# A change to a kernel

A Trainium2 kernel in Tile for eight cores. Each change is traced through the code before it is run; then its result is given, and at the end why.

## The reference

~~~python
import numpy as np
import jax
import jax.numpy as jnp
def _softmax(x, axis=-1):
    return jax.nn.softmax(x, axis=axis)
def _gelu(x):
    return jax.nn.gelu(x, approximate=True)
def _silu(x):
    return jax.nn.silu(x)
def _sigmoid(x):
    return jax.nn.sigmoid(x)
def _layernorm(x, axis=-1, eps=1e-05):
    m = jnp.mean(x, axis=axis, keepdims=True)
    v = jnp.var(x, axis=axis, keepdims=True)
    return (x - m) / jnp.sqrt(v + eps)
def _scatter_add(tgt, idx, src, axis=0):
    return tgt.at[idx].add(src)
def _segment_sum(src, seg, n):
    return jax.ops.segment_sum(src, seg, n)
kernel_name = 'mk_conv_seq_d2_conv_nchw512_r4_6c5825'
def setup_float32(seed: int=0):
    np.random.seed(seed)
    _w = jnp.asarray
    def _rec_inputs():
        import jax
        import jax.numpy as jnp
        _gk = jax.random.key(0)
        x = -0.0003929 + 0.9999 * jax.random.normal(jax.random.fold_in(_gk, 1), (32, 128, 32, 32), jnp.float32)
        return x
    x = _rec_inputs()
    def _L0_conv_setup():
        import jax, jax.numpy as jnp
        import numpy as np
        GROUPS = 32
        EPS = 1e-05
        def _group_norm(x, w, b):
            B, C, H, W = x.shape
            xg = x.reshape(B, GROUPS, C // GROUPS, H, W)
            mean = xg.mean(axis=(2, 3, 4), keepdims=True)
            var = xg.var(axis=(2, 3, 4), keepdims=True)
            xg = (xg - mean) * jax.lax.rsqrt(var + EPS)
            return xg.reshape(B, C, H, W) * w[None, :, None, None] + b[None, :, None, None]
        key = jax.random.key(0)
        ks = jax.random.split(key, 7)
        B, C, H, W = (32, 128, 32, 32)
        x = jax.random.normal(ks[0], (B, C, H, W), dtype=jnp.float32)
        gn_w = jnp.ones((C,), dtype=jnp.float32)
        gn_b = jnp.zeros((C,), dtype=jnp.float32)
        qkv_w = jax.random.normal(ks[1], (3 * C, C), dtype=jnp.float32) * C ** (-0.5)
        qkv_b = jax.random.normal(ks[2], (3 * C,), dtype=jnp.float32) * 0.02
        proj_w = jax.random.normal(ks[3], (C, C), dtype=jnp.float32) * C ** (-0.5)
        proj_b = jax.random.normal(ks[4], (C,), dtype=jnp.float32) * 0.02
        return {'x': x, 'gn_w': gn_w, 'gn_b': gn_b, 'qkv_w': qkv_w, 'qkv_b': qkv_b, 'proj_w': proj_w, 'proj_b': proj_b}
    _L0_conv_all = _L0_conv_setup()
    _L0_conv_in = {k: v for k, v in _L0_conv_all.items() if k in ('gn_w', 'gn_b', 'qkv_w', 'qkv_b', 'proj_w', 'proj_b')}
    del _L0_conv_all
    def _L1_conv_setup():
        import jax, jax.numpy as jnp
        import numpy as np
        B, C, H, W = (4, 128, 16, 16)
        CQK = C // 8
        key = jax.random.key(0)
        ks = jax.random.split(key, 8)
        s = 0.05
        return {'x': jax.random.normal(ks[0], (B, C, H, W), dtype=jnp.float32), 'Wq': jax.random.normal(ks[1], (CQK, C), dtype=jnp.float32) * s, 'bq': jax.random.normal(ks[2], (CQK,), dtype=jnp.float32) * s, 'Wk': jax.random.normal(ks[3], (CQK, C), dtype=jnp.float32) * s, 'bk': jax.random.normal(ks[4], (CQK,), dtype=jnp.float32) * s, 'Wv': jax.random.normal(ks[5], (C, C), dtype=jnp.float32) * s, 'bv': jax.random.normal(ks[6], (C,), dtype=jnp.float32) * s, 'gamma': jax.random.normal(ks[7], (1,), dtype=jnp.float32)}
    _L1_conv_all = _L1_conv_setup()
    _L1_conv_in = {k: v for k, v in _L1_conv_all.items() if k in ('Wq', 'bq', 'Wk', 'bk', 'Wv', 'bv', 'gamma')}
    del _L1_conv_all
    return {'x': x, 'L0_conv_gn_w': _L0_conv_in['gn_w'], 'L0_conv_gn_b': _L0_conv_in['gn_b'], 'L0_conv_qkv_w': _L0_conv_in['qkv_w'], 'L0_conv_qkv_b': _L0_conv_in['qkv_b'], 'L0_conv_proj_w': _L0_conv_in['proj_w'], 'L0_conv_proj_b': _L0_conv_in['proj_b'], 'L1_conv_Wq': _L1_conv_in['Wq'], 'L1_conv_bq': _L1_conv_in['bq'], 'L1_conv_Wk': _L1_conv_in['Wk'], 'L1_conv_bk': _L1_conv_in['bk'], 'L1_conv_Wv': _L1_conv_in['Wv'], 'L1_conv_bv': _L1_conv_in['bv'], 'L1_conv_gamma': _L1_conv_in['gamma']}
def reference_float32(x, L0_conv_gn_w, L0_conv_gn_b, L0_conv_qkv_w, L0_conv_qkv_b, L0_conv_proj_w, L0_conv_proj_b, L1_conv_Wq, L1_conv_bq, L1_conv_Wk, L1_conv_bk, L1_conv_Wv, L1_conv_bv, L1_conv_gamma):
    import jax
    import jax.numpy as jnp
    def _L0_conv_ref(x, gn_w, gn_b, qkv_w, qkv_b, proj_w, proj_b):
        import jax, jax.numpy as jnp
        import numpy as np
        GROUPS = 32
        EPS = 1e-05
        def _group_norm(x, w, b):
            B, C, H, W = x.shape
            xg = x.reshape(B, GROUPS, C // GROUPS, H, W)
            mean = xg.mean(axis=(2, 3, 4), keepdims=True)
            var = xg.var(axis=(2, 3, 4), keepdims=True)
            xg = (xg - mean) * jax.lax.rsqrt(var + EPS)
            return xg.reshape(B, C, H, W) * w[None, :, None, None] + b[None, :, None, None]
        B, C, H, W = x.shape
        h = _group_norm(x, gn_w, gn_b).reshape(B, C, H * W)
        qkv = jnp.einsum('oc,bcn->bon', qkv_w, h) + qkv_b[None, :, None]
        q, k, v = jnp.split(qkv, 3, axis=1)
        scale = C ** (-0.5)
        attn = jax.nn.softmax(jnp.einsum('bcn,bcm->bnm', q, k) * scale, axis=-1)
        h = jnp.einsum('bcm,bnm->bcn', v, attn)
        h = jnp.einsum('oc,bcn->bon', proj_w, h) + proj_b[None, :, None]
        return x + h.reshape(B, C, H, W)
    def _L1_conv_ref(x, Wq, bq, Wk, bk, Wv, bv, gamma):
        import jax, jax.numpy as jnp
        import numpy as np
        B, C, H, W = (4, 128, 16, 16)
        CQK = C // 8
        b, c, h, w = x.shape
        hw = h * w
        q = jnp.einsum('bchw,dc->bdhw', x, Wq) + bq[None, :, None, None]
        k = jnp.einsum('bchw,dc->bdhw', x, Wk) + bk[None, :, None, None]
        v = jnp.einsum('bchw,dc->bdhw', x, Wv) + bv[None, :, None, None]
        q = q.reshape(b, -1, hw)
        k = k.reshape(b, -1, hw)
        v = v.reshape(b, -1, hw)
        attn = jax.nn.softmax(jnp.einsum('bdi,bdj->bij', q, k), axis=-1)
        out = jnp.einsum('bcj,bij->bci', v, attn).reshape(b, c, h, w)
        return gamma[0] * out + x
    def _gn(v, G=32, eps=1e-05):
        B_, C_, H_, W_ = v.shape
        g = v.reshape(B_, G, C_ // G, H_, W_)
        m = jnp.mean(g, axis=(2, 3, 4), keepdims=True)
        s = jnp.var(g, axis=(2, 3, 4), keepdims=True)
        return ((g - m) / jnp.sqrt(s + eps)).reshape(v.shape)
    def _ln_c(v, eps=1e-06):
        m = jnp.mean(v, axis=1, keepdims=True)
        s = jnp.var(v, axis=1, keepdims=True)
        return (v - m) / jnp.sqrt(s + eps)
    def _ln_t(v, eps=1e-05):
        m = jnp.mean(v, axis=-1, keepdims=True)
        s = jnp.var(v, axis=-1, keepdims=True)
        return (v - m) / jnp.sqrt(s + eps)
    def _to_tokens(v):
        B_, C_, H_, W_ = v.shape
        return v.reshape(B_, C_, H_ * W_).transpose(0, 2, 1)
    def _from_tokens(t, like):
        B_, C_, H_, W_ = like.shape
        return t.transpose(0, 2, 1).reshape(B_, C_, H_, W_)
    x = _L0_conv_ref(x, L0_conv_gn_w, L0_conv_gn_b, L0_conv_qkv_w, L0_conv_qkv_b, L0_conv_proj_w, L0_conv_proj_b)
    x = _L1_conv_ref(x, L1_conv_Wq, L1_conv_bq, L1_conv_Wk, L1_conv_bk, L1_conv_Wv, L1_conv_bv, L1_conv_gamma)
    return x
_drawn_inputs = setup_float32
def setup_float32(seed=0):
    import zlib
    import numpy as np
    out = dict(_drawn_inputs(seed))
    spreads = {'L0_conv_gn_w': (1.0, 0.2), 'L0_conv_gn_b': (0.0, 0.1)}
    factors = {'L0_conv_proj_b': 2.794,
     'L1_conv_Wq': 8.0,
     'L1_conv_bq': 8.0,
     'L1_conv_Wk': 8.0,
     'L1_conv_bk': 8.0,
     'L1_conv_Wv': 8.0,
     'L1_conv_bv': 8.0}
    for name, (base, spread) in spreads.items():
        noise = np.random.default_rng([zlib.crc32(name.encode()), seed]).standard_normal(out[name].shape)
        drawn = base * np.exp(spread * noise) if base else spread * noise
        out[name] = jnp.asarray(drawn.astype(out[name].dtype))
    for name, factor in factors.items():
        out[name] = (out[name] * factor).astype(out[name].dtype)
    return out
def setup_inputs():
    return {k: jnp.asarray(v).astype(jnp.bfloat16) for k, v in setup_float32(0).items()}
def reference(**inputs):
    out = reference_float32(**{k: v.astype(jnp.float32) for k, v in inputs.items()})
    return jax.tree.map(lambda v: v.astype(jnp.bfloat16), out)
~~~

## The kernel

This version passes the check below.

~~~python
from concourse import mybir
import concourse.bass as bass
from concourse.masks import make_identity
from concourse.libnrt import PhysicalAddress
from concourse.replica_groups import get_dma_mask_from_physical, logical_to_physical_core_id
BF = mybir.dt.bfloat16
F32 = mybir.dt.float32
FR = mybir.dt.float32r
ACTF = mybir.ActivationFunctionType
OP = mybir.AluOpType
AX = mybir.AxisListType
NB = 4
N = 1024
C = 128
HN = 512
SAFE_LO, SAFE_HI = 1e-30, 1e30
BANKS = {"ex": 3, "sm": 3}
PRI = (0, 3, 1, 40, 6, 8)
SCALE = float(C) ** -0.5
def input_shard_spec():
    return {}
def col(ap):
    return ap.unsqueeze(1)
class Schedule:
    LAT = 0.2
    def __init__(self, slots):
        self.ops = []
        self.slots = slots
    def op(self, eng, deps, emit, prio, alloc=None, release=(), lat=None, k32=0):
        o = dict(eng=eng, deps=[d for d in deps if d is not None], emit=emit, prio=prio, alloc=alloc,
                 release=list(release), lat=lat, k32=k32, end=None, start=None)
        self.ops.append(o)
        return o
    def run(self):
        engines = sorted({e for o in self.ops for e in o["eng"]})
        free = {e: 0.0 for e in engines}
        queue = {p: [0.0] * k for p, k in self.slots.items()}
        head = {p: 0 for p in self.slots}
        waiting = list(self.ops)
        order = []
        now = 0.0
        lanes = 0.0
        burst = 0
        was32 = False
        while waiting:
            best = None
            nxt = float("inf")
            for o in waiting:
                if any(d["end"] is None for d in o["deps"]):
                    continue
                t0 = max([0.0] + [d["end"] + (self.LAT if d["lat"] is None else d["lat"]) for d in o["deps"]])
                if o["alloc"]:
                    q = queue[o["alloc"]][head[o["alloc"]] % self.slots[o["alloc"]]]
                    if q is None:
                        continue
                    t0 = max(t0, q)
                for e in o["eng"]:
                    t = max(t0, free[e])
                    if t <= now:
                        p = o["prio"]
                        if e == "PE" and was32 and o["k32"] and burst + o["k32"] <= 4:
                            p -= 1000
                        if best is None or p < best[0]:
                            best = (p, o, e)
                    else:
                        nxt = min(nxt, t)
            if best is None:
                assert nxt < float("inf"), "no work can start"
                now = nxt
                continue
            _, o, e = best
            dur = o["eng"][e]
            o["start"] = now
            end = now + dur
            if e == "PE":
                if o["k32"]:
                    if was32 and burst + o["k32"] <= 4:
                        burst += o["k32"]
                        end = max(lanes, now + dur)
                        free[e] = now + 0.03
                    else:
                        begin = max(now + (0 if was32 else 0.1), lanes if was32 else 0)
                        end = begin + dur
                        burst = o["k32"]
                        free[e] = begin + 0.03
                    lanes = end
                    was32 = True
                else:
                    if was32:
                        end = max(lanes, now) + 0.1 + dur
                    was32 = False
                    free[e] = end
            else:
                free[e] = end
            o["end"] = end
            if o["alloc"]:
                p = o["alloc"]
                o["slot"] = head[p] % self.slots[p]
                queue[p][o["slot"]] = None
                head[p] += 1
            for r in o["release"]:
                r["left"] = r.get("left", r.get("users", 1)) - 1
                if r["left"] == 0:
                    queue[r["alloc"]][r["slot"]] = end + self.LAT
            waiting.remove(o)
            order.append((o, e))
        return order
def kernel(tc, ins, outs):
    nc = tc.nc
    ins = {k: v[tuple(slice(None) for _ in v.shape)] for k, v in ins.items()}
    out = outs[0][:, :, :, :]
    x_in = ins["x"].rearrange("b c h w -> c b (h w)")
    out_all = out.rearrange("b c h w -> c b (h w)")
    out_v = out.rearrange("(r b) c h w -> b c r (h w)", r=8)
    from contextlib import ExitStack
    with ExitStack() as es:
        cst = es.enter_context(tc.sbuf_pool(name="cst", bufs=1))
        inner = es.enter_context(ExitStack())
        wk = inner.enter_context(tc.sbuf_pool(name="wk", bufs=2))
        pp = inner.enter_context(tc.sbuf_pool(name="pp", bufs=2))
        big = inner.enter_context(tc.psum_pool(name="big", bufs=BANKS["ex"]))
        mxp = inner.enter_context(tc.psum_pool(name="mxp", bufs=1))
        sml = inner.enter_context(tc.psum_pool(name="sml", bufs=BANKS["sm"]))
        xs = []
        for b in range(NB):
            t = cst.tile([C, N], BF, name=f"x{b}")
            xs.append(t)
        for arm in tc.SwitchCoreId([mybir.EngineType.SP], n=128):
            r0 = arm.logical % 8 * NB
            for b in range(NB):
                nc.sync.dma_start(out=xs[b][:], in_=x_in[:, r0 + b, :])
        w3 = cst.tile([C, 3, C], BF, name="w3")
        nc.scalar.dma_start(out=w3[:], in_=ins["L0_conv_qkv_w"].rearrange("(t p) c -> p t c", p=C))
        pw = cst.tile([C, C], BF, name="pw")
        nc.sync.dma_start(out=pw[:], in_=ins["L0_conv_proj_w"])
        vecs = cst.tile([C, 8], BF, name="vecs")
        nc.scalar.dma_start(out=vecs[:, 0:1], in_=col(ins["L0_conv_gn_w"]))
        nc.scalar.dma_start(out=vecs[:, 1:2], in_=col(ins["L0_conv_gn_b"]))
        nc.scalar.dma_start(out=vecs[:, 2:5], in_=ins["L0_conv_qkv_b"].rearrange("(t p) -> p t", p=C))
        nc.gpsimd.dma_start(out=vecs[:, 5:6], in_=col(ins["L0_conv_proj_b"]))
        nc.gpsimd.dma_start(out=vecs[:, 6:7], in_=col(ins["L1_conv_bv"]))
        nc.gpsimd.dma_start(out=vecs[:, 7:8], in_=ins["L1_conv_gamma"].unsqueeze(1).to_broadcast([C, 1]))
        wqk = cst.tile([16, 2, C], BF, name="wqk")
        nc.sync.dma_start(out=wqk[:, 0, :], in_=ins["L1_conv_Wq"])
        nc.sync.dma_start(out=wqk[:, 1, :], in_=ins["L1_conv_Wk"])
        wv1 = cst.tile([C, C], BF, name="wv1")
        nc.sync.dma_start(out=wv1[:], in_=ins["L1_conv_Wv"])
        bqk = cst.tile([C, 2], BF, name="bqk")
        nc.gpsimd.memset(bqk[:], 0.0)
        for i, nm in enumerate(("L1_conv_bq", "L1_conv_bk")):
            for j in range(4):
                nc.gpsimd.dma_start(out=bqk[32 * j + 1:32 * j + 17, i:i + 1], in_=col(ins[nm]))
        identf = cst.tile([C, C], F32, name="identf")
        make_identity(nc, identf[:])
        ident = cst.tile([C, C], BF, name="ident")
        nc.vector.tensor_copy(ident[:], identf[:])
        g4 = cst.tile([C, 32, 4], F32, name="g4")
        nc.gpsimd.memset(g4[:], 0.25)
        nc.gpsimd.affine_select(out=g4[:], in_=g4[:], compare_op=OP.is_ge, fill=0.0, base=0,
                                pattern=[[-4, 32], [0, 4]], channel_multiplier=1)
        nc.gpsimd.affine_select(out=g4[:], in_=g4[:], compare_op=OP.is_ge, fill=0.0, base=3,
                                pattern=[[4, 32], [0, 4]], channel_multiplier=-1)
        vf = cst.tile([C, 8], F32, name="vf")
        nc.vector.tensor_copy(vf[:], vecs[:])
        bqkf = cst.tile([C, 2], F32, name="bqkf")
        nc.vector.tensor_copy(bqkf[:], bqk[:])
        for j in range(4):
            nc.vector.memset(bqkf[32 * j:32 * j + 1, 1:2], 1.0)
        mhalf = cst.tile([C, NB], F32, name="mhalf")
        nc.gpsimd.memset(mhalf[:], -0.5)
        def affine(tiles, pool, psum, pname):
            k = len(tiles)
            ms, sq, gm, ve, rs, aa, bb = (pool.tile([C, NB, 2] if n in ("ms", "gm") else [C, NB], F32, name=n, bufs=1)
                                          for n in ("ms", "sq", "gm", "ve", "rs", "aa", "bb"))
            gp = []
            def stats(i):
                st = pool.tile([C, 2, 6], F32, name="st")
                for hh in range(2):
                    nc.vector.bn_stats(st[:, hh, :], tiles[i][:, hh * HN:(hh + 1) * HN])
                nc.vector.bn_aggr(ms[:, i, :], st[:])
            def square():
                nc.vector.tensor_mul(sq[:, :k], ms[:, :k, 0], ms[:, :k, 0])
                nc.vector.tensor_add(ms[:, :k, 1], ms[:, :k, 1], sq[:, :k])
            def group():
                gp.append(psum.tile([C, 512], F32, name=pname))
                nc.tensor.matmul(gp[0][:, 0:2 * k], g4[:].rearrange("p a b -> p (a b)"),
                                 ms[:, :k, :].rearrange("p a b -> p (a b)"), start=True, stop=True)
            def variance():
                nc.vector.tensor_copy(gm[:, :k, :], gp[0][:, 0:2 * k].rearrange("p (a b) -> p a b", b=2))
                nc.vector.tensor_mul(sq[:, :k], gm[:, :k, 0], gm[:, :k, 0])
                nc.vector.scalar_tensor_tensor(ve[:, :k], gm[:, :k, 1], 1e-5, sq[:, :k], OP.add, OP.subtract)
            def root():
                nc.gpsimd.tensor_tensor(rs[:, :k], ve[:, :k], mhalf[:, :k], OP.pow)
            def coefs():
                nc.vector.tensor_scalar(aa[:, :k], rs[:, :k], vf[:, 0:1], None, OP.mult)
                nc.vector.tensor_mul(bb[:, :k], gm[:, :k, 0], aa[:, :k])
                nc.vector.tensor_scalar(bb[:, :k], bb[:, :k], -1.0, vf[:, 1:2], OP.mult, OP.add)
            return stats, square, group, variance, root, coefs, aa, bb
        def affine_now(tiles, pool, psum, pname):
            stats, square, group, variance, root, coefs, aa, bb = affine(tiles, pool, psum, pname)
            for i in range(len(tiles)):
                stats(i)
            for f in (square, group, variance, root, coefs):
                f()
            return aa, bb
        hs = [cst.tile([C, N], BF, name=f"h{b}") for b in range(NB)]
        aa, bb = affine_now(xs[0:1], wk, sml, "sm")
        nc.vector.tensor_scalar(hs[0][:], xs[0][:], aa[:, 0:1], bb[:, 0:1], OP.mult, OP.add)
        p0 = sml.tile([C, 512], F32, name="sm")
        nc.tensor.matmul(p0[:, 0:128], w3[:, 0, :], w3[:, 1, :], start=True, stop=True)
        nc.tensor.matmul(p0[:, 128:129], w3[:, 1, :], vecs[:, 2:3], start=True, stop=True)
        a0 = cst.tile([C, C], BF, name="a0")
        nc.vector.tensor_scalar(a0[:], p0[:, 0:128], SCALE, None, OP.mult)
        u0 = cst.tile([C, 1], F32, name="u0")
        nc.vector.tensor_scalar(u0[:], p0[:, 128:129], SCALE, None, OP.mult)
        pT = sml.tile([C, 512], BF, name="sm")
        nc.tensor.transpose(pT[:, 0:128], pw[:], ident[:])
        nc.tensor.transpose(pT[:, 128:256], wv1[:], ident[:])
        nc.tensor.transpose(pT[:, 256:272], wqk[:, 0, :], ident[0:16, 0:16])
        nc.tensor.transpose(pT[:, 272:288], wqk[:, 1, :], ident[0:16, 0:16])
        pwT = cst.tile([C, C], BF, name="pwT")
        nc.vector.tensor_copy(pwT[:], pT[:, 0:128])
        wv1T = cst.tile([C, C], FR, name="wv1T")
        nc.vector.tensor_scalar(wv1T[:], pT[:, 128:256], vf[:, 7:8], None, OP.mult)
        wq4 = cst.tile([C, 4, 32], FR, name="wq4")
        wk4 = cst.tile([C, 4, 32], FR, name="wk4")
        zer = cst.tile([C, C], F32, name="zer")
        nc.gpsimd.memset(zer[:], 0.0)
        for w4, o in ((wq4, 256), (wk4, 272)):
            nc.vector.tensor_copy(w4[:].rearrange("p a b -> p (a b)"), zer[:])
            nc.vector.tensor_copy(w4[:, :, 1:17], pT[:, o:o + 16].unsqueeze(1).to_broadcast([C, 4, 16]))
        p1 = sml.tile([C, 512], F32, name="sm")
        nc.tensor.matmul(p1[:, 0:128], w3[:, 2, :], pwT[:], start=True, stop=True)
        nc.tensor.matmul(p1[:, 128:129], pwT[:], vecs[:, 4:5], start=True, stop=True)
        w2 = cst.tile([C, C], BF, name="w2")
        nc.vector.tensor_copy(w2[:], p1[:, 0:128])
        pbv = cst.tile([C, 1], F32, name="pbv")
        nc.vector.tensor_add(pbv[:], p1[:, 128:129], vf[:, 5:6])
        gbv = cst.tile([C, 1], F32, name="gbv")
        nc.vector.tensor_mul(gbv[:], vf[:, 6:7], vf[:, 7:8])
        vts = [cst.tile([C, 8, C + 1], BF, name=f"vt{i}") for i in range(8)]
        for t in vts:
            nc.gpsimd.memset(t[:, :, C:C + 1], 1.0)
        x1s = [wk.tile([C, N], FR, name="x1", bufs=NB) for b in range(NB)]
        fins = xs
        rls = cst.tile([C, 2, NB, 8], F32, name="rls")
        wq4f = wq4[:].rearrange("p a b -> p (a b)")
        wk4f = wk4[:].rearrange("p a b -> p (a b)")
        fl = cst.tile([1, 8], F32, name="fl")
        nc.vector.memset(fl[:], float(NB * N))
        okc = cst.tile([C, 2], F32, name="okc")
        ok = cst.tile([C, 2, NB * 8], F32, name="ok")
        onec = cst.tile([C, 1], F32, name="onec")
        nc.vector.memset(onec[:], 1.0)
        def safe_rows():
            r0 = rls[:, 0, :, :].rearrange("p a b -> p (a b)")
            nc.vector.tensor_scalar(ok[:, 0, :], r0, SAFE_LO, None, OP.is_ge)
            nc.vector.scalar_tensor_tensor(ok[:, 1, :], r0, SAFE_HI, ok[:, 0, :], OP.is_le, OP.mult)
            nc.vector.tensor_reduce(okc[:, 0:1], ok[:, 1, :], AX.X, OP.add)
        def count_safe(box):
            box.append(sml.tile([C, 512], F32, name="sm"))
            nc.tensor.matmul(box[0][0:1, 0:1], okc[:, 0:1], onec[:], start=True, stop=True)
        recv = [cst.tile([C, 7, N], BF, name=f"recv{b}") for b in range(NB)]
        def mask_of(src, dst):
            return get_dma_mask_from_physical(src, dst)
        def send(cc, k):
            for arm in tc.SwitchCoreId([mybir.EngineType.Pool, mybir.EngineType.SP], n=128):
                rank = arm.logical % 8
                chip = arm.logical - rank
                home = logical_to_physical_core_id(chip)
                if rank == 0:
                    if k == 0:
                        cc.wait_entry_barrier(synchronizes=[r[:] for r in recv] + [fl[:]])
                    total = sum(bin(mask_of(logical_to_physical_core_id(chip + r), home)).count("1")
                                for r in range(1, 8))
                    if k == "flags":
                        continue
                    for kk in ([k - 1] if k else []) + ([k, "flags"] if k == 2 * NB - 1 else []):
                        if kk == "flags":
                            cc.wait_inc(cc.sems[2 * NB], total, acquire=[fl[:]])
                            continue
                        b, hh = divmod(kk, 2)
                        sl = slice(hh * HN, (hh + 1) * HN)
                        nc.sync.dma_start(out=out_v[b][:, 0, sl], in_=fins[b][:, sl])
                        cc.wait_inc(cc.sems[kk], total, acquire=[recv[b][:, :, sl]])
                        nc.sync.dma_start(out=out_v[b][:, 1:8, sl], in_=recv[b][:, :, sl])
                else:
                    pa = PhysicalAddress.from_phys(home)
                    kw = dict(pid=pa.pnc, routing_id=pa.rid, dma_engine_mask=mask_of(arm.pa.phys, home))
                    if k == "flags":
                        cc.remote_dma(fl[0:1, rank:rank + 1], okc[0:1, 1:2], remote_sem=cc.sems[2 * NB], **kw)
                        continue
                    b, hh = divmod(k, 2)
                    sl = slice(hh * HN, (hh + 1) * HN)
                    cc.remote_dma(recv[b][:, rank - 1, sl], fins[b][:, sl], remote_sem=cc.sems[k], **kw)
        cc = inner.enter_context(tc.collective(replica_groups=[list(range(8))],
                                               shared_outs=[r[:] for r in recv] + [fl[:]], sems=2 * NB + 1))
        sch = Schedule({"ex": BANKS["ex"], "mx": 1, "sm": BANKS["sm"], "Pa": 16, "Pb": 16})
        engine = {"ACT": nc.scalar, "DVE": nc.vector}
        lane = [0]
        def row(k):
            lane[0] = (lane[0] + 1) % 4
            return slice(32 * lane[0], 32 * lane[0] + 32)
        def add(e, dst, src, bias):
            if e == "ACT":
                nc.scalar.activation(dst, src, ACTF.Identity, bias=bias)
            else:
                nc.vector.tensor_scalar(dst, src, bias, None, OP.add)
        def copy(e, dst, src):
            if e == "ACT":
                nc.scalar.copy(dst, src)
            else:
                nc.vector.tensor_copy(dst, src)
        def half(hh):
            return slice(hh * HN, (hh + 1) * HN)
        def through(pname, pe_dur, pe_deps, pe_emit, ev, ev_emit, prio, tile=(HN, F32), ev_deps=(), lat=None):
            box = []
            def first(e):
                shape, dt = tile
                box.append(sml.tile([C] + (list(shape) if isinstance(shape, tuple) else [shape]), dt, name="sm"))
                pe_emit(box[0])
            a = sch.op({"PE": pe_dur}, pe_deps, first, prio, alloc="sm")
            z = sch.op(ev, [a] + list(ev_deps), lambda e: ev_emit(e, box[0]), prio, release=[a], lat=lat)
            return z
        ADD = {"ACT": 0.571, "DVE": 0.663}
        CPY = {"ACT": 0.478, "DVE": 0.598}
        def mm_proj(w, src, hh):
            return lambda ps: nc.tensor.matmul(ps[:], w, src[:, half(hh)], start=True, stop=True)
        def values(src, w, vt, g, deps, prio):
            def pe(ps):
                for i in range(4):
                    m = g * 4 + i
                    nc.tensor.matmul(ps[:, i, :], src[:, m * C:(m + 1) * C], w[:], start=True, stop=True)
            return through("sm", 0.28, deps, pe, CPY, lambda e, ps: copy(e, vt[:, g * 4:g * 4 + 4, 0:C], ps[:]), prio,
                           tile=((4, C), F32))
        def attend(tag, b, score, score_deps, k32, vt, vdeps, resid, bias, dst, rl, prio):
            res, norms = [], []
            for hh in range(2):
                pts, exps = {}, []
                for m in range(8):
                    box = []
                    def pe_h(e, m=m, box=box, hh=hh):
                        box.append(big.tile([C, HN], F32, name="bg"))
                        score(box[0], m, hh)
                    def act(e, m=m, box=box, pts=pts):
                        pts[m] = pp.tile([C, HN], BF, name=f"P{tag}", bufs=16)
                        nc.scalar.activation(pts[m][:], box[0][:], ACTF.Exp)
                    a = sch.op({"PE": 0.27}, score_deps(m, hh), pe_h, prio + 10 * hh + m * 0.1, alloc="ex", k32=k32)
                    x = sch.op({"ACT": 0.478}, [a], act, prio + 10 * hh + m * 0.1, alloc="P" + tag, release=[a])
                    exps.append(x)
                ob = []
                nrm = []
                for x in exps:
                    x["users"] = 4
                for j2 in range(2):
                    box = []
                    parts = []
                    for part in range(2):
                        def pe(e, part=part, j2=j2, box=box, pts=pts):
                            if part == 0:
                                box.append(sml.tile([C, 2, C + 1], F32, name="sm"))
                            j = 2 * j2 + part
                            for m in range(8):
                                nc.tensor.matmul(box[0][:, part, :], pts[m][:, j * C:(j + 1) * C], vt[:, m, :],
                                                 start=m == 0, stop=m == 7)
                        parts.append(sch.op({"PE": 0.53}, exps + vdeps + parts, pe, prio + 10 * hh + 5 + j2 * 0.2 - part * 3,
                                            alloc="sm" if part == 0 else None, release=exps,
                                            lat=0.0 if part == 0 else None))
                    def norm(e, j2=j2, box=box, ob=ob, hh=hh):
                        if j2 == 0:
                            ob.append(wk.tile([C, 4, C], BF, name=f"o{tag}"))
                        q = 2 * hh + j2
                        r = rl[:, 2 * q:2 * q + 2]
                        nc.vector.reciprocal(r, box[0][:, :, C])
                        nc.vector.tensor_tensor(ob[0][:, 2 * j2:2 * j2 + 2, :], box[0][:, :, 0:C],
                                                r.unsqueeze(2).to_broadcast([C, 2, C]), OP.mult)
                    nrm.append(sch.op({"DVE": 0.53}, [parts[1]], norm, prio + 10 * hh + 5 + j2 * 0.2 - 3,
                                      release=[parts[0]]))
                norms += nrm
                def pe_b(ps, ob=ob):
                    for j in range(4):
                        nc.tensor.transpose(ps[:, j, :], ob[0][:, j, :], ident[:])
                def back(e, ps, hh=hh):
                    nc.vector.scalar_tensor_tensor(dst[:, half(hh)], resid[:, half(hh)], bias[:],
                                                   ps[:].rearrange("p a b -> p (a b)"), OP.add, OP.add)
                res.append(through("sm", 0.28, nrm, pe_b, {"DVE": 0.663}, back, prio + 10 * hh + 2, tile=((4, C), BF)))
            return res, norms
        gstats, gsquare, ggroup, gvariance, groot, gcoefs, gaa, gbb = affine(xs[1:], wk, sml, "sm")
        hdone = [None] * NB
        gs = [sch.op({"DVE": 1.25}, [], lambda e, i=i: gstats(i), 60) for i in range(NB - 1)]
        g1 = sch.op({"DVE": 0.35}, gs, lambda e: gsquare(), 60)
        g2 = sch.op({"PE": 0.1}, [g1], lambda e: ggroup(), 60, alloc="sm")
        g3 = sch.op({"DVE": 0.5}, [g2], lambda e: gvariance(), 60, release=[g2])
        g4_ = sch.op({"POOL": 0.4}, [g3], lambda e: groot(), 60)
        g5 = sch.op({"DVE": 0.5}, [g4_], lambda e: gcoefs(), 60)
        for b in range(1, NB):
            hdone[b] = sch.op({"POOL": 1.5}, [g5], lambda e, b=b: nc.gpsimd.tensor_scalar(
                hs[b][:], xs[b][:], gaa[:, b - 1:b], gbb[:, b - 1:b], OP.mult, OP.add), 60 + b)
        norm0 = []
        for b in range(NB):
            P0 = 100 * b
            t = wk.tile([C, N], BF, name="t", bufs=NB)
            ts = [through("sm", 0.27, [hdone[b]], mm_proj(a0[:], hs[b], hh), ADD,
                          lambda e, ps, hh=hh, t=t: add(e, t[:, half(hh)], ps[:], u0[:]), P0 + PRI[0] + hh * 5) for hh in range(2)]
            vs = [values(hs[b], w2, vts[b], g, [hdone[b]], P0 + PRI[1] + g) for g in range(2)]
            def score0(ps, m, hh, b=b, t=t):
                nc.tensor.matmul(ps[:], hs[b][:, m * C:(m + 1) * C], t[:, half(hh)], start=True, stop=True)
            x1d, nn = attend("a", b, score0, lambda m, hh, ts=ts: [ts[hh]], 0, vts[b], vs, xs[b], pbv, x1s[b],
                             rls[:, 0, b, :], P0 + PRI[2])
            norm0 += nn
            P1 = P0 + PRI[3]
            x1 = x1s[b]
            q4 = [wk.tile([C, HN], FR, name=f"q4{hh}", bufs=NB) for hh in range(2)]
            k4 = wk.tile([C, N], FR, name="k4", bufs=NB)
            nm = wk.tile([C, 8], F32, name="nm")
            qd, kd = [], []
            for hh in range(2):
                kd.append(through("sm", 0.27, [x1d[hh]], mm_proj(wk4f, x1, hh), ADD,
                                  lambda e, ps, hh=hh, k4=k4: add(e, k4[:, half(hh)], ps[:], bqkf[:, 1:2]), P1))
                qd.append(through("sm", 0.27, [x1d[hh]], mm_proj(wq4f, x1, hh), ADD,
                                  lambda e, ps, hh=hh, q4=q4: add(e, q4[hh][:], ps[:], bqkf[:, 0:1]), P1 + 1))
            ws = [values(x1, wv1T, vts[4 + b], g, [x1d[g]], P1 + PRI[4] + g) for g in range(2)]
            dmas = []
            for hh in range(2):
                mxs = []
                for j in range(4):
                    box = []
                    def pe(e, box=box, hh=hh, j=j, q4=q4, k4=k4):
                        box.append(mxp.tile([C, 2, HN], F32, name="mx"))
                        for i in range(2):
                            g = row(0)
                            nc.tensor.matmul(box[0][:, i, :], q4[hh][g, j * C:(j + 1) * C], k4[g, half(i)],
                                             start=True, stop=True)
                    def mx(e, box=box, hh=hh, j=j, nm=nm):
                        nc.vector.tensor_reduce(nm[:, 4 * hh + j:4 * hh + j + 1], box[0][:], AX.XY, OP.max, negate=True)
                    a = sch.op({"PE": 0.28}, kd + [qd[hh]], pe, P1 + 2 + 5 * hh + j * 0.1, alloc="mx", k32=2)
                    mxs.append(sch.op({"DVE": 1.131}, [a], mx, P1 + 2 + 5 * hh + j * 0.1, release=[a]))
                tm = wk.tile([16, C], FR, name="tm", bufs=4)
                n16 = wk.tile([C, 4, 4], F32, name="n16", bufs=4)
                rep = sch.op({"POOL": 0.15}, mxs, lambda e, hh=hh, nm=nm, n16=n16: nc.gpsimd.tensor_copy(
                    n16[:], nm[:, 4 * hh:4 * hh + 4].unsqueeze(2).to_broadcast([C, 4, 4])), 0)
                def pe_t(ps, n16=n16):
                    nc.tensor.transpose(ps[0:16, :], n16[:].rearrange("p a b -> p (a b)"), identf[:])
                cp = through("sm", 0.12, [rep], pe_t, {"ACT": 0.2, "DVE": 0.2},
                             lambda e, ps, tm=tm: copy(e, tm[:], ps[0:16, :]), P1 - 20, tile=(C, F32))
                def spread(e, hh=hh, tm=tm, q4=q4):
                    for a in range(4):
                        nc.sync.dma_start(out=q4[hh][0:C:32, a * C:(a + 1) * C].bitcast(F32),
                                          in_=tm[4 * a:4 * a + 4, :].bitcast(F32))
                dmas.append(sch.op({"SP": 0.3}, [cp], spread, 0, lat=2.3))
            def score1(ps, m, hh, q4=q4, k4=k4):
                g = row(0)
                nc.tensor.matmul(ps[:], k4[g, m * C:(m + 1) * C], q4[hh][g, :], start=True, stop=True)
            fin, _ = attend("b", b, score1, lambda m, hh, dmas=dmas: [dmas[hh]], 1, vts[4 + b], ws, x1[:].bitcast(F32),
                            gbv, fins[b], rls[:, 1, b, :], P1 + PRI[5])
            for hh in range(2):
                sch.op({"POOL": 0.2}, [fin[hh]], lambda e, k=2 * b + hh: send(cc, k), 0)
        box = []
        f1 = sch.op({"DVE": 0.4}, norm0, lambda e: safe_rows(), 300)
        f2 = sch.op({"PE": 0.1}, [f1], lambda e: count_safe(box), 300, alloc="sm")
        f3 = sch.op({"DVE": 0.1}, [f2], lambda e: nc.vector.tensor_copy(okc[0:1, 1:2], box[0][0:1, 0:1]), 300, release=[f2])
        f4 = sch.op({"POOL": 0.2}, [f3], lambda e: send(cc, "flags"), 0)
        order = sch.run()
        with tc.manual_schedule(engines={mybir.EngineType.PE, mybir.EngineType.Activation, mybir.EngineType.DVE}):
            for o, e in order:
                o["emit"](e)
        def safe_batch(ib, sp, sps, spm):
            x = sp.tile([C, N], BF, name="sx")
            nc.sync.dma_start(out=x[:], in_=x_in[:, bass.ds(ib, 1), :].rearrange("c b n -> c (b n)"))
            aa, bb = affine_now([x], sp, spm, "spm")
            h = sp.tile([C, N], BF, name="sh")
            nc.vector.tensor_scalar(h[:], x[:], aa[:, 0:1], bb[:, 0:1], OP.mult, OP.add)
            def project(w, src, dst, bias, eng=nc.scalar):
                for hh in range(2):
                    p = spm.tile([C, HN], F32, name="spm")
                    sl = slice(hh * HN, (hh + 1) * HN)
                    nc.tensor.matmul(p[:], w, src[:, sl], start=True, stop=True)
                    nc.scalar.activation(dst[:, sl], p[:], ACTF.Identity, bias=bias)
            def attend(qf, kk, src, w, resid, bias, dst):
                v = sp.tile([C, 8, C], BF, name="sv")
                for m in range(8):
                    p = spm.tile([C, HN], F32, name="spm")
                    nc.tensor.matmul(p[:, 0:C], src[:, m * C:(m + 1) * C], w, start=True, stop=True)
                    nc.vector.tensor_copy(v[:, m, :], p[:, 0:C])
                for j in range(8):
                    s = sps.tile([C, 2, HN], F32, name="ss")
                    for i in range(2):
                        nc.tensor.matmul(s[:, i, :], qf[:, j * C:(j + 1) * C], kk[:, i * HN:(i + 1) * HN],
                                         start=True, stop=True)
                    nm = sp.tile([C, 3], F32, name="snm")
                    nc.vector.tensor_reduce(nm[:, 0:1], s[:], AX.XY, OP.max, negate=True)
                    p = sp.tile([C, 8, C], BF, name="spr")
                    nc.scalar.activation(p[:].rearrange("p a b -> p (a b)"), s[:].rearrange("p a b -> p (a b)"),
                                         ACTF.Exp, bias=nm[:, 0:1])
                    nc.vector.tensor_reduce(nm[:, 1:2], p[:], AX.XY, OP.add)
                    nc.vector.reciprocal(nm[:, 2:3], nm[:, 1:2])
                    pt = spm.tile([C, 8, C], BF, name="spm")
                    for m in range(8):
                        nc.tensor.transpose(pt[:, m, :], p[:, m, :], ident[:])
                    ptt = sp.tile([C, 8, C], BF, name="spt")
                    nc.vector.tensor_copy(ptt[:], pt[:])
                    o = spm.tile([C, HN], F32, name="spm")
                    for m in range(8):
                        nc.tensor.matmul(o[:, 0:C], ptt[:, m, :], v[:, m, :], start=m == 0, stop=m == 7)
                    on = sp.tile([C, C], BF, name="son")
                    nc.vector.tensor_scalar(on[:], o[:, 0:C], nm[:, 2:3], None, OP.mult)
                    tr = spm.tile([C, 8, C], BF, name="spm")
                    nc.tensor.transpose(tr[:, 0, :], on[:], ident[:])
                    sl = slice(j * C, (j + 1) * C)
                    nc.vector.scalar_tensor_tensor(dst[:, sl], resid[:, sl], bias, tr[:, 0, :], OP.add, OP.add)
            t = sp.tile([C, N], BF, name="st")
            project(a0[:], h, t, u0[:])
            x1 = sp.tile([C, N], FR, name="sx1")
            attend(t, h, h, w2[:], x, pbv[:], x1)
            q = sp.tile([C, N], FR, name="sq4")
            k = sp.tile([C, N], FR, name="sk4")
            project(wq4f, x1, q, bqkf[:, 0:1])
            project(wk4f, x1, k, bqkf[:, 1:2])
            y = sp.tile([C, N], BF, name="sy")
            attend(q[0:32, :], k[0:32, :], x1, wv1T[:], x1[:].bitcast(F32), gbv[:], y)
            nc.sync.dma_start(out=out_all[:, bass.ds(ib, 1), :].rearrange("c b n -> c (b n)"), in_=y[:])
        inner.close()
        fs = cst.tile([1, 2], F32, name="fs")
        nc.vector.tensor_add(fl[0:1, 0:1], fl[0:1, 0:1], okc[0:1, 1:2])
        nc.vector.tensor_reduce(fs[:, 0:1], fl[:], AX.X, OP.add)
        fi = cst.tile([1, 1], mybir.dt.int32, name="fi")
        nc.vector.tensor_scalar(fi[:], fs[:, 0:1], float(9 * NB * N), None, OP.not_equal)
        flag = nc.values_load(fi[0:1, 0:1], min_val=0, max_val=1)
        with tc.If(flag != 0):
            with tc.sbuf_pool(name="sp", bufs=1) as sp, tc.psum_pool(name="sps", bufs=2) as sps, \
                    tc.psum_pool(name="spm", bufs=2) as spm:
                with tc.For_i(0, 8 * NB, 1) as ib:
                    safe_batch(ib, sp, sps, spm)
~~~

## The check

Each version is built for the chip and then run in the instruction-level simulator with its race detector on. The run must end, and the outputs must be finite and agree with the reference within bounds. A version can fail by a data race, a semaphore race, a deadlock, NaN or inf, wrong values, a read of memory that it has not written, or a refusal by the build. The simulator fills memory that was never written with NaN and refuses most reads of bytes that still belong to an earlier tile. Tile gives a tile its slot at its first write; tiles of one tag take their slots in the order in which the code first writes them, while other ready work may be reordered; a deadlock over slots is found when the kernel is built.

## Change 1, to the kernel above

~~~diff
--- before.py
+++ after.py
@@ -21,90 +21,50 @@
     return {}
 def col(ap):
     return ap.unsqueeze(1)
+ENGINE = dict(P="PE", A="ACT", D="DVE", G="POOL", S="SP")
+ORDER = """
+17P 0D 11P 18A 13P 12A 1D 15P 14A 19P 16A 21P 2D 20A 23P 22A 25P 24A 27P 3D 26A 29P 4P 28A 31P 5D 30A 33P 32A 6G
+43P 34A 7D 45P 44A 35P 8G 46A 38P 36P 39P 10G 37D 159P 40D 47P 153P 160D 48A 49P 9G 51P 154A 437P 439P 50A 438D
+53P 443P 52A 161P 440D 157P 54A 163P 444D 162A 301P 165P 164A 158D 167P 299P 166A 302D 169P 168A 41P 300D 171P
+170A 155P 42D 173P 172A 297P 175P 174A 156D 55P 176A 67P 298D 57P 56A 75P 185P 58A 68D 187P 69P 76A 189P 70A 59P
+60P 62P 61D 63P 177P 64D 186A 178P 188A 191P 190A 179D 180P 192A 193P 195P 194A 197P 181P 196A 199P 198A 182D
+65P 327P 200A 66D 441P 329P 328A 201P 442D 330A 71P 202P 72A 73P 203D 331P 74A 79P 333P 332A 80D 204P 334A 205P
+77P 206D 81P 335P 78D 207P 336A 337P 82D 339P 338A 183P 341P 340A 295P 208D 83P 342A 445P 184D 296A 213P 447P
+84D 446A 449P 211P 214A 209P 303P 212A 210D 217P 85P 304A 215P 448A 86D 343P 216A 344P 450A 305P 87G 345D 221P
+218A 307P 306A 222D 309P 308A 346P 310A 347P 223P 311P 348D 224D 313P 312A 315P 349P 314A 88P 317P 350D 89A 219P
+316A 225P 90S 451P 220A 226D 361P 318A 453P 355P 362A 319P 356D 452A 322P 454A 227P 103P 105P 320P 228D 104A
+107P 106A 323P 108A 321D 229G 109P 111P 91P 357P 324D 110A 92D 113P 325P 112A 114A 115P 230P 326D 116A 117P 93P
+455P 358D 231A 118A 457P 232S 94D 456A 353P 351P 458A 459P 119P 354A 352D 95P 460A 120P 96D 245P 247P 249P 461P
+246A 121D 248A 97P 462P 250A 98D 251P 253P 255P 464P 252A 463D 99G 254A 233P 465P 256A 234D 257P 259P 122P 258A
+466D 235P 260A 123P 236D 261P 264P 124D 237P 469P 238D 125P 470A 471P 473P 472A 262P 126D 474A 239P 475P 263D
+151G 477P 240D 476A 100P 479P 265P 101A 478A 102S 481P 480A 241G 266D 375P 483P 482A 376D 267P 484A 242P 359P
+243A 360A 268D 244S 377P 127P 129P 131P 378D 293G 485P 128A 130A 486P 132A 379P 133P 135P 488P 487D 134A 380D
+489P 136A 137P 139P 467P 490D 138A 381P 141P 468D 491P 140A 142A 269P 382D 271P 493P 270A 501P 494A 273P 492D
+275P 363P 383G 272A 579D 497P 274A 364D 503P 276A 277P 279P 504A 281P 502D 278A 365P 280A 366D 580P 283P 282A
+498A 581D 367P 582G 284A 495P 368D 285P 496A 286P 505P 288P 287D 506D 289P 384P 499P 290D 385A 507P 500A 386S
+291P 508D 143P 144P 292D 509P 146P 145D 294G 510D 147P 411P 413P 415P 148D 412A 511P 414A 512D 149P 416A 417P
+419P 418A 421P 150D 513G 369P 420A 423P 514P 422A 370D 152G 425P 424A 515A 426A 516S 517P 371G 372P 518D 427P
+373A 374S 428P 430P 429D 431P 519P 387P 389P 391P 432D 388A 520D 433P 390A 393P 392A 395P 434D 394A 521P 397P
+396A 522D 399P 436G 398A 401P 400A 529P 523P 402A 531P 530A 403P 524D 532A 406P 525G 526P 533P 535P 537P 404P
+527A 528S 534A 407P 536A 405D 538A 539P 541P 408D 540A 543P 409P 542A 553P 410D 544A 555P 554A 557P 545P 435G
+556A 558A 546P 559P 561P 563P 548P 547D 560A 562A 549P 564A 565P 567P 550D 566A 551P 568A 552D 569P 572P 577G
+570P 573P 571D 574D 575P 576D 578G
+""".split()
 class Schedule:
-    LAT = 0.2
-    def __init__(self, slots):
+    def __init__(self):
         self.ops = []
-        self.slots = slots
-    def op(self, eng, deps, emit, prio, alloc=None, release=(), lat=None, k32=0):
-        o = dict(eng=eng, deps=[d for d in deps if d is not None], emit=emit, prio=prio, alloc=alloc,
-                 release=list(release), lat=lat, k32=k32, end=None, start=None)
-        self.ops.append(o)
-        return o
+    def op(self, eng, deps, emit, *_, **__):
+        self.ops.append((emit, [d for d in deps if d is not None], eng))
+        return len(self.ops) - 1
     def run(self):
-        engines = sorted({e for o in self.ops for e in o["eng"]})
-        free = {e: 0.0 for e in engines}
-        queue = {p: [0.0] * k for p, k in self.slots.items()}
-        head = {p: 0 for p in self.slots}
-        waiting = list(self.ops)
-        order = []
-        now = 0.0
-        lanes = 0.0
-        burst = 0
-        was32 = False
-        while waiting:
-            best = None
-            nxt = float("inf")
-            for o in waiting:
-                if any(d["end"] is None for d in o["deps"]):
-                    continue
-                t0 = max([0.0] + [d["end"] + (self.LAT if d["lat"] is None else d["lat"]) for d in o["deps"]])
-                if o["alloc"]:
-                    q = queue[o["alloc"]][head[o["alloc"]] % self.slots[o["alloc"]]]
-                    if q is None:
-                        continue
-                    t0 = max(t0, q)
-                for e in o["eng"]:
-                    t = max(t0, free[e])
-                    if t <= now:
-                        p = o["prio"]
-                        if e == "PE" and was32 and o["k32"] and burst + o["k32"] <= 4:
-                            p -= 1000
-                        if best is None or p < best[0]:
-                            best = (p, o, e)
-                    else:
-                        nxt = min(nxt, t)
-            if best is None:
-                assert nxt < float("inf"), "no work can start"
-                now = nxt
-                continue
-            _, o, e = best
-            dur = o["eng"][e]
-            o["start"] = now
-            end = now + dur
-            if e == "PE":
-                if o["k32"]:
-                    if was32 and burst + o["k32"] <= 4:
-                        burst += o["k32"]
-                        end = max(lanes, now + dur)
-                        free[e] = now + 0.03
-                    else:
-                        begin = max(now + (0 if was32 else 0.1), lanes if was32 else 0)
-                        end = begin + dur
-                        burst = o["k32"]
-                        free[e] = begin + 0.03
-                    lanes = end
-                    was32 = True
-                else:
-                    if was32:
-                        end = max(lanes, now) + 0.1 + dur
-                    was32 = False
-                    free[e] = end
-            else:
-                free[e] = end
-            o["end"] = end
-            if o["alloc"]:
-                p = o["alloc"]
-                o["slot"] = head[p] % self.slots[p]
-                queue[p][o["slot"]] = None
-                head[p] += 1
-            for r in o["release"]:
-                r["left"] = r.get("left", r.get("users", 1)) - 1
-                if r["left"] == 0:
-                    queue[r["alloc"]][r["slot"]] = end + self.LAT
-            waiting.remove(o)
-            order.append((o, e))
-        return order
+        done = set()
+        for w in ORDER:
+            k, e = int(w[:-1]), ENGINE[w[-1]]
+            emit, deps, eng = self.ops[k]
+            assert e in eng and done.issuperset(deps)
+            emit(e)
+            done.add(k)
+        assert len(done) == len(self.ops)
 def kernel(tc, ins, outs):
     nc = tc.nc
     ins = {k: v[tuple(slice(None) for _ in v.shape)] for k, v in ins.items()}
@@ -295,7 +255,7 @@
                     cc.remote_dma(recv[b][:, rank - 1, sl], fins[b][:, sl], remote_sem=cc.sems[k], **kw)
         cc = inner.enter_context(tc.collective(replica_groups=[list(range(8))],
                                                shared_outs=[r[:] for r in recv] + [fl[:]], sems=2 * NB + 1))
-        sch = Schedule({"ex": BANKS["ex"], "mx": 1, "sm": BANKS["sm"], "Pa": 16, "Pb": 16})
+        sch = Schedule()
         engine = {"ACT": nc.scalar, "DVE": nc.vector}
         lane = [0]
         def row(k):
@@ -350,8 +310,6 @@
                     exps.append(x)
                 ob = []
                 nrm = []
-                for x in exps:
-                    x["users"] = 4
                 for j2 in range(2):
                     box = []
                     parts = []
@@ -416,9 +374,9 @@
             qd, kd = [], []
             for hh in range(2):
                 kd.append(through("sm", 0.27, [x1d[hh]], mm_proj(wk4f, x1, hh), ADD,
-                                  lambda e, ps, hh=hh, k4=k4: add(e, k4[:, half(hh)], ps[:], bqkf[:, 1:2]), P1))
+                                  lambda e, ps, hh=hh, k4=k4: add(e, k4[:, half(hh)], ps[:], bqkf[:, 1:2]), P1 + 3 * hh))
                 qd.append(through("sm", 0.27, [x1d[hh]], mm_proj(wq4f, x1, hh), ADD,
-                                  lambda e, ps, hh=hh, q4=q4: add(e, q4[hh][:], ps[:], bqkf[:, 0:1]), P1 + 1))
+                                  lambda e, ps, hh=hh, q4=q4: add(e, q4[hh][:], ps[:], bqkf[:, 0:1]), P1 + 1 + 3 * hh))
             ws = [values(x1, wv1T, vts[4 + b], g, [x1d[g]], P1 + PRI[4] + g) for g in range(2)]
             dmas = []
             for hh in range(2):
@@ -460,10 +418,8 @@
         f2 = sch.op({"PE": 0.1}, [f1], lambda e: count_safe(box), 300, alloc="sm")
         f3 = sch.op({"DVE": 0.1}, [f2], lambda e: nc.vector.tensor_copy(okc[0:1, 1:2], box[0][0:1, 0:1]), 300, release=[f2])
         f4 = sch.op({"POOL": 0.2}, [f3], lambda e: send(cc, "flags"), 0)
-        order = sch.run()
         with tc.manual_schedule(engines={mybir.EngineType.PE, mybir.EngineType.Activation, mybir.EngineType.DVE}):
-            for o, e in order:
-                o["emit"](e)
+            sch.run()
         def safe_batch(ib, sp, sps, spm):
             x = sp.tile([C, N], BF, name="sx")
             nc.sync.dma_start(out=x[:], in_=x_in[:, bass.ds(ib, 1), :].rearrange("c b n -> c (b n)"))
~~~

### Trace

1. The hunks in order.
   - Hunk 1 removes the greedy list scheduler. It adds a fixed word list `ORDER`, an `ENGINE` letter map, and a `Schedule` whose `op` returns an index and whose `run` asserts engine and dependencies, then emits. This touches the first-write order of tags `sm`, `bg`, `mx`, `Pa`, `Pb`, `oa`, `ob`, and the order of the `send` calls.
   - Hunk 2 makes `sch = Schedule()` without slot counts.
   - Hunk 3 drops `x["users"] = 4`.
   - Hunk 4 changes the priorities of `kd`/`qd`, which `op` now swallows in `*_`.
   - Hunk 5 calls `sch.run()` inside `manual_schedule`.

2. Numbering. `gs` are 0-2, `g1`..`g5` 3-7, and `hdone[1..3]` 8-10. Batch 0 starts at 11.
   - `ts` 11-14 and `vs` 15-18. Attention a, half 0: scores/exps 19-34, parts and norms 35-40, back 41/42. Half 1: 43-66.
   - `kd`/`qd` 67-74 and `ws` 75-78. Max block half 0: 79-86, `rep` 87, `cp` 88/89, spread 90; half 1: 91-102.
   - Attention b: 103-126 and 127-150. Sends: 151 and 152.
   - That is 142 ops, so later batches start at 153, 295 and 437. The tail is 579-582. `582G` is `f4`, and 583 ops in all fit the list.

3. Can the asserts refuse the build? First trips: `17P`, `11P`, `13P` have dependency `None`; `159P` needs 8, and `8G` precedes it. Middle: `327P` (batch 2, half 1) needs `ts[1]` = 298, and `298D` is earlier; `103P` needs spread 90, and `90S` is earlier; `375P` needs 352, 356 and 358, all earlier. Late: `553P` needs 528, and `528S` is earlier; `578G` needs 576, and `576D` is earlier. `579D` needs every a-norm, the last being `490D`, which is earlier. Engine letters match (for example `ADD` on A or D, sends on G). The asserts hold at these places.

4. Does a `norm` with `j2 == 1` run before `j2 == 0` and index an empty `ob`? The pairs 37/40, 61/64, 179/182, 203/206, 345/348, 321/324, 463/466, 487/490, 121/124, 263/266, 287/290, 145/148, 429/432, 405/408, 547/550 and 571/574 all appear in ascending order. No empty list is indexed.

5. Slots of `sm`, three. No cycle can come from this tag if each new first write has the reader of the tile three before it earlier in the list.
   - Start: 35, 38, 159, 153; `37D` precedes `153P`.
   - Then for 437 that tile is 38 (`40D` earlier), for 439 it is 159 (`160D`), for 443 it is 153 (`154A`).
   - Middle: 261, 264, 125, 100; for 100 it is 261, and `263D` is earlier. For 580 it is 501, and `502D` is earlier; for 495 it is 497, and `498A` is earlier.
   - Last: for 569 it is 545 (`547D`), for 572 it is 548 (`550D`), for 575 it is 551 (`552D`).

   No `sm` cycle shows.

6. The other pools. `bg`, three: 245, 247, 249 need 456A, 458A, 460A, all earlier; 283 follows `278A`. `mx`, one: 81 follows `80D`, 221 follows `86D`, 375 follows `240D`, 505 follows `368D`, 517 follows `370D`. `Pa`, sixteen: the mixed run 446, 304, 448, 450, 306, 308, 310, 312 replaces batch 1 half 1, whose parts end at `205P`; the ninth, `314A`, needs batch 2 half 1, whose last part `347P` is earlier. `Pb`: `128A` follows `123P`, `412A` follows `147P`, `530A` follows `431P`. `nm`, two: batch 2 first writes at `376D`, after `87G` and `99G`. No deadlock over slots shows at these places.

7. The order of the sends. The list has `151G`, `293G`, `582G`, `294G`, `152G`, `436G`, `435G`, `577G`, `578G`. With `k=2 * b + hh`, that is k = 0, 2, flags, 3, 1, 5, 4, 6, 7. Does `send` on rank 0 tolerate that? Its loop is `for kk in ([k - 1] if k else [])`: a call with k stores half k-1, not half k. The op's dependency is only `[fin[hh]]`, its own half. So half k-1 is guarded by nothing but emission order.

8. Run on rank 0 for `293G`, k = 2: kk = 1, b = 0, hh = 1, `sl` = 512:1024. It emits `nc.sync.dma_start(out=out_v[b][:, 0, sl], in_=fins[b][:, sl])`. Which write of `fins[0][:, 512:1024]` precedes it? `fins = xs`, and the final value is written by `back` with `dst = fins[b]`, op 150. `150D` stands much later, after `149P`; even its first scores follow `102S`. At `293G` the bytes hold the loaded `x` of image 0. Dependencies come from access history, so the DMA reads the input tile and op 150 becomes a later write that must wait for that read. There is no data race and no unwritten memory: the bytes are defined, but stale.

9. Is that half stored again? kk = 1 arises only for k = 2. `152G`, k = 1, handles kk = 0. k = 7 handles 6, 7 and flags. So `out_v[0][:, 0, 512:1024]` keeps the raw input.

10. Same question for the others. `436G`, k = 5: kk = 4, `fins[2][:, 0:512]`, written by `410D`, which comes after `436G`; stale again. `294G` stores kk = 2 (`268D` earlier), `435G` kk = 3 (`292D`), `577G` kk = 5 (`434D`), `578G` kk = 6 and 7 (`552D`, `576D`). Two halves on rank 0 are wrong; ranks 1-7 send their own half k with `fin` done.

11. Does the permuted order hang instead? Rank 0 at k = 2 waits in `cc.wait_inc(cc.sems[kk], total, ...)` for sems[1]; ranks 1-7 raise that at `152G` without waiting on rank 0 except for the entry barrier, which rank 0 meets at `k == 0`, its first send. Each half has its own semaphore, so no increment of another half can satisfy the wait. Rank 0's later spreads queue behind that wait, which ends once the other ranks reach k = 1. No cycle appears. The internals of `tc.collective` are not printed; the Trainium skill does not say more.

12. Can the stale fallback be masked? The safety flag counts only row sums, so the `tc.If` path does not rerun. The raw `x` lacks the `pbv` shift, the first attention term and `gamma * out`, with `L1_conv_Wv` scaled by 8 and `proj_b` by 2.794. The difference is of the size of the data in those halves.

13. Weighing. Slots, operands and dependencies close at the places checked. The certain fault is in the send order: rank 0 stores two image halves before their final write is emitted, on every schedule. The forecast is finite but wrong output. A tolerance averaged over all 64 halves on rank 0 and its peers is the main way to be mistaken; a hang in the collective is the second.

Verdict before the run: it gives wrong values (chance of passing: 5 in 100).

### Result

The version gave wrong values.

~~~text
AssertionError: relative error 5.696536e-02 > 2e-2
assert 0.05696535744138587 < 0.02
~~~

## Trying a fix

Steps 7 to 10 found this: rank 0's stale stores of halves 1 and 4 explain the finite output and the relative error 5.696536e-02 against 2e-2. A repair must store a half whose own send call has passed; remembering the previous call does so and keeps `ORDER` and the one-call lag.

~~~diff
--- before.py
+++ after.py
@@ -224,5 +224,9 @@
         def mask_of(src, dst):
             return get_dma_mask_from_physical(src, dst)
+        sent = []
         def send(cc, k):
+            prev = sent[-1:]
+            if k != "flags":
+                sent.append(k)
             for arm in tc.SwitchCoreId([mybir.EngineType.Pool, mybir.EngineType.SP], n=128):
                 rank = arm.logical % 8
@@ -236,5 +240,5 @@
                     if k == "flags":
                         continue
-                    for kk in ([k - 1] if k else []) + ([k, "flags"] if k == 2 * NB - 1 else []):
+                    for kk in prev + ([k, "flags"] if len(sent) == 2 * NB else []):
                         if kk == "flags":
                             cc.wait_inc(cc.sems[2 * NB], total, acquire=[fl[:]])
~~~

The calls run k = 0, 2, flags, 3, 1, 5, 4, 6, 7, so rank 0 now stores 0, 2, 3, 1, 5, 4, then 6, 7 and the flags: each half once, after its final `back`. Peers send each stored half without needing rank 0's later work, so its queued stores can finish. The new risk is a wait or queue order on SP that differs from before, or a second numerical fault behind the stale halves; both look small. Chance of passing: 92 in 100.

The patched version passed the check.

The pass confirms that the stale halves caused the error; no other fault shows in the simulator, and the patched version was not run on a chip. The patch cures the fault and gives up no part of the change: `ORDER` stands. The words "must store a half whose own send call has passed" are too strict: half 7 is stored inside its own call, after 576D. The test `if k == 0` still assumes that k = 0 is sent first, which this `ORDER` keeps.

## Why change 1 failed

The rule comes from the code and Tile's traced dependencies: a read emitted before a write gets the old bytes, and the write waits for it. The op of a send declares only its own `[fin[hh]]`, so nothing declared covers the half before. The first kernel passes, so its simulated scheduler evidently emitted each send k after the writer of half k-1; nothing printed asserts that. A chip would be harmed too: the program itself reads old data.

The trace in hindsight. The forecast was right. Steps 7 to 10 decided it, with the right order of sends and the right two halves.

Step 11 is false in "Rank 0 at k = 2 waits in `cc.wait_inc(cc.sems[kk], total, ...)`": that call executes nothing and holds no engine. The later DMA that reads `recv[0][:, :, 512:1024]` waits for the count, so the spreads that step 11 puts behind "that wait" can at most queue behind that DMA on SP. Its finding of no hang stands: the failing run ended, and so did that of the patched version.

Step 12's "of the size of the data in those halves" was a guess. If the error is a whole-output norm ratio, which is not printed, 0.057 divided by the square root of 2/64 gives about 0.32.

The result settles both doubts of step 13: no hang appeared, and averaging did not hide the error.

To carry over. When a computed emission order is replaced by a fixed list, compare all that each op reads and writes with its declared dependencies, and check against the list whatever they leave out, as the store of half k-1 here.
